# A change to a kernel

A Trainium2 kernel in raw Bass. Each change is traced through the code before it is run; then its result is given, and at the end why.

## The reference

~~~python
import numpy as np
import jax
import jax.numpy as jnp
def _softmax(x, axis=-1):
    return jax.nn.softmax(x, axis=axis)
def _gelu(x):
    return jax.nn.gelu(x, approximate=True)
def _silu(x):
    return jax.nn.silu(x)
def _sigmoid(x):
    return jax.nn.sigmoid(x)
def _layernorm(x, axis=-1, eps=1e-05):
    m = jnp.mean(x, axis=axis, keepdims=True)
    v = jnp.var(x, axis=axis, keepdims=True)
    return (x - m) / jnp.sqrt(v + eps)
def _scatter_add(tgt, idx, src, axis=0):
    return tgt.at[idx].add(src)
def _segment_sum(src, seg, n):
    return jax.ops.segment_sum(src, seg, n)
kernel_name = 'mk_xattn_ffn_d1_seqx_r4_f4103c'
def setup_inputs(seed: int=0):
    np.random.seed(seed)
    _w = jnp.asarray
    def _rec_inputs():
        import jax
        import jax.numpy as jnp
        _rk = jax.random.key(seed)
        x = -7.109e-05 + 0.9999 * jax.random.normal(jax.random.fold_in(_rk, 1), (4, 512, 512), jnp.float32)
        _lenS = 512 - jax.random.randint(jax.random.fold_in(_rk, 7), (4,), 0, max(1, 512 // 4) + 1, jnp.int32)
        _lenS2 = 512 - jax.random.randint(jax.random.fold_in(_rk, 8), (4,), 0, max(1, 512 // 4) + 1, jnp.int32)
        _ctx_512P = jax.random.normal(jax.random.fold_in(_rk, 11), (4, 16, 128), jnp.float32)
        _ctx_512c = jax.random.dirichlet(jax.random.fold_in(_rk, 511), 0.3 * jnp.ones((16,), jnp.float32), (4, 512))
        _ctx_512t = jnp.einsum('bsk,bkd->bsd', _ctx_512c, _ctx_512P)
        _ctx_512t = _ctx_512t * jax.lax.rsqrt(jnp.mean(jnp.square(_ctx_512t)) + 1e-12) * 0.953939
        ctx_512 = 2.81802e-05 + 1.00001 * (_ctx_512t + 0.3 * jax.random.normal(jax.random.fold_in(_rk, 611), (4, 512, 128), jnp.float32))
        return (x, ctx_512)
    x, ctx_512 = _rec_inputs()
    def _L0_xattn_setup():
        import jax, jax.numpy as jnp
        import numpy as np
        EPS = 1e-06
        IMAGE_DIMS = 512
        key = jax.random.key(seed)
        k1, k2, k3 = jax.random.split(key, 3)
        B, I, J, D = (16, 512, 512, 128)
        p = jax.random.normal(k1, (B, I, J), dtype=jnp.float32)
        k_v = jax.random.normal(k2, (B, J, D), dtype=jnp.float32)
        W_k = jax.random.normal(k3, (D, D), dtype=jnp.float32) * (1.0 / np.sqrt(D))
        b_k = jnp.zeros((D,), dtype=jnp.float32)
        ln_gamma = jnp.ones((J,), dtype=jnp.float32)
        ln_beta = jnp.zeros((J,), dtype=jnp.float32)
        return {'p': p, 'k_v': k_v, 'W_k': W_k, 'b_k': b_k, 'ln_gamma': ln_gamma, 'ln_beta': ln_beta}
    _L0_xattn_all = _L0_xattn_setup()
    _L0_xattn_in = {k: v for k, v in _L0_xattn_all.items() if k in ('W_k', 'b_k', 'ln_gamma', 'ln_beta')}
    del _L0_xattn_all
    def _L0_ffn_setup():
        import jax, jax.numpy as jnp
        import numpy as np
        TOP_K = 2
        key = jax.random.key(seed)
        ks = jax.random.split(key, 5)
        B, T, D, E, H = (4, 512, 512, 8, 352)
        s = 1.0 / np.sqrt(D)
        sh = 1.0 / np.sqrt(H)
        return {'x': jax.random.normal(ks[0], (B, T, D), dtype=jnp.float32), 'Wg': jax.random.normal(ks[1], (E, D), dtype=jnp.float32) * s, 'W1': jax.random.normal(ks[2], (E, H, D), dtype=jnp.float32) * s, 'W2': jax.random.normal(ks[3], (E, H, D), dtype=jnp.float32) * s, 'W3': jax.random.normal(ks[4], (E, D, H), dtype=jnp.float32) * sh}
    _L0_ffn_all = _L0_ffn_setup()
    _L0_ffn_in = {k: v for k, v in _L0_ffn_all.items() if k in ('Wg', 'W1', 'W2', 'W3')}
    del _L0_ffn_all
    return {'x': x, 'ctx_512': ctx_512, 'L0_xattn_W_k': _L0_xattn_in['W_k'], 'L0_xattn_b_k': _L0_xattn_in['b_k'], 'L0_xattn_ln_gamma': _L0_xattn_in['ln_gamma'], 'L0_xattn_ln_beta': _L0_xattn_in['ln_beta'], 'L0_ffn_Wg': _L0_ffn_in['Wg'], 'L0_ffn_W1': _L0_ffn_in['W1'], 'L0_ffn_W2': _L0_ffn_in['W2'], 'L0_ffn_W3': _L0_ffn_in['W3']}
def reference(x, ctx_512, L0_xattn_W_k, L0_xattn_b_k, L0_xattn_ln_gamma, L0_xattn_ln_beta, L0_ffn_Wg, L0_ffn_W1, L0_ffn_W2, L0_ffn_W3):
    import jax
    import jax.numpy as jnp
    def _L0_xattn_ref(p, k_v, W_k, b_k, ln_gamma, ln_beta):
        import jax, jax.numpy as jnp
        import numpy as np
        EPS = 1e-06
        IMAGE_DIMS = 512
        kv = k_v @ W_k.T + b_k
        out = jnp.einsum('bij,bjd->bid', p, kv)
        scale = IMAGE_DIMS ** (-0.5)
        sim = jnp.einsum('bid,bjd->bij', out, kv) * scale
        mu = jnp.mean(sim, axis=-1, keepdims=True)
        var = jnp.var(sim, axis=-1, keepdims=True)
        sim = (sim - mu) * jax.lax.rsqrt(var + EPS) * ln_gamma + ln_beta
        attn = jax.nn.softmax(sim, axis=-1)
        return attn
    def _L0_ffn_ref(x, Wg, W1, W2, W3):
        import jax, jax.numpy as jnp
        import numpy as np
        TOP_K = 2
        E = Wg.shape[0]
        scores = jnp.einsum('btd,ed->bte', x, Wg)
        topk_s, topk_i = jax.lax.top_k(scores, TOP_K)
        probs = jax.nn.softmax(topk_s, axis=-1)
        onehot = (topk_i[..., None] == jnp.arange(E)).astype(x.dtype)
        w = jnp.einsum('btk,btke->bte', probs, onehot)
        y = jnp.zeros_like(x)
        for e in range(E):
            h = jax.nn.silu(jnp.einsum('btd,hd->bth', x, W1[e])) * jnp.einsum('btd,hd->bth', x, W2[e])
            y = y + w[..., e:e + 1] * jnp.einsum('bth,dh->btd', h, W3[e])
        return y
    x = x + _L0_xattn_ref(_layernorm(x, axis=-1), ctx_512, L0_xattn_W_k, L0_xattn_b_k, L0_xattn_ln_gamma, L0_xattn_ln_beta)
    x = x + _L0_ffn_ref(_layernorm(x, axis=-1), L0_ffn_Wg, L0_ffn_W1, L0_ffn_W2, L0_ffn_W3)
    return x
_drawn_inputs = setup_inputs
def setup_inputs(seed=0):
    import zlib
    import numpy as np
    out = dict(_drawn_inputs(seed))
    spreads = {'L0_xattn_b_k': (0.0, 2.0),
     'L0_xattn_ln_gamma': (1.0, 0.6),
     'L0_xattn_ln_beta': (0.0, 2.0)}
    factors = {'ctx_512': 2.93, 'L0_xattn_W_k': 5.095}
    for name, (base, spread) in spreads.items():
        noise = np.random.default_rng([zlib.crc32(name.encode()), seed]).standard_normal(out[name].shape)
        drawn = base * np.exp(spread * noise) if base else spread * noise
        out[name] = jnp.asarray(drawn.astype(out[name].dtype))
    for name, factor in factors.items():
        out[name] = (out[name] * factor).astype(out[name].dtype)
    return out
~~~

## The kernel

This version passes the check below. Parts that the changes do not touch are left out, as marked.

~~~python
from contextlib import ExitStack
import numpy as np
import concourse.bass as bass
from concourse import mybir
ALU = mybir.AluOpType
ACT = mybir.ActivationFunctionType
F32, F16, BF16, I32, U32 = mybir.dt.float32, mybir.dt.float16, mybir.dt.bfloat16, mybir.dt.int32, mybir.dt.uint32
AX = mybir.AxisListType
P = 128
B, N, D = 4, 512, 512
C = 128
E, H = 8, 352
T = B * N
TPB = N // P
G = T // P
DC = D // P
HCH = [(0, 128), (128, 128), (256, 96)]
HC = len(HCH)
TOPK = 2
NT = (TOPK * T + E * (P - 1)) // P
NQ = NT + 1
ROW = D + 4
XEPS, SEPS = 1e-5, 1e-6
NTHR = T // P
W12N, W3N = DC * 2 * H, HC * D
WH = W12N // 2
RING = 4
WARM_GATHER = 28
NSCALE = 2.0 ** 10
WSCALE = 2.0 ** 15
def wait(eng, sem, value):
    if isinstance(value, int) and value <= 0:
        return
    eng.wait_ge(sem, value)
def build(nc, x, xT, ctxT, wkT, bk, gamma, beta, wgT, w12, w3, out):
    ctx = ExitStack()
    with ctx:
        def sb(name, shape, dt=F32):
            return ctx.enter_context(nc.sbuf_tensor(name, shape, dt))
        def sem(name):
            return ctx.enter_context(nc.semaphore(name))
        bank = [ctx.enter_context(nc.psum_tensor(f"bank{i}", [P, 512], F32)) for i in range(8)]
        n_table = nc.dram_tensor("n_table", [T, ROW], F32, kind="Internal").ap()
        Wp = sb("Wp", [P, E * 2 * W12N], F16)
        W3 = sb("W3", [P, E * W3N])
        wst = [W3[:, k * W12N:(k + 1) * W12N] for k in range(RING)]
# ... lines 47 to 57 left out
        kv_s = sb("kv_s", [P, N])
        kvg_s = sb("kvg_s", [P, N])
# ... lines 60 to 62 left out
        prod_s = sb("prod_s", [P, N])
        L_s = sb("L_s", [P, 2, N])
        x1_s = sb("x1_s", [P, 2, D])
        n_s = sb("n_s", [P, 2, D])
        nT_s = sb("nT_s", [P, 2, D])
        junk = sb("junk", [P, D])
        ident = sb("ident", [P, P])
        below = sb("below", [P, P], F16)
        ones16 = sb("ones16", [P, P], F16)
# ... lines 72 to 95 left out
        yinv = sb("yinv", [P, E])
# ... lines 97 to 119 left out
        wrow = sb("wrow", [P, G, 4])
# ... lines 121 to 134 left out
        tfree = sb("tfree", [P, 2 * NQ])
        gidx = sb("gidx", [P, NQ], U32)
        sidx = sb("sidx", [P, NQ], U32)
        gcol = sb("gcol", [P, 2], U32)
        scol = sb("scol", [P, 2], U32)
        ecol = sb("ecol", [P, NQ])
        ecoli = sb("ecoli", [P, NQ], I32)
        oh_r = xT_s[:, 0:G * TOPK * P // 2].bitcast(F16).rearrange("p (c r) -> p c r", r=P)
        oh_q = ctx_s[:, 0:G * TOPK * NQ // 2].bitcast(F16).rearrange("p (c q) -> p c q", q=NQ)
        cmp_t = beta_s[:, 0:NQ * E].rearrange("p (t e) -> p t e", e=E)
        zrow = prod_s
        w3junk = stage[:, 2 * W12N - W3N:2 * W12N - W3N // 2].bitcast(BF16)
        x_flat = x_s[:, :, :].rearrange("p a n -> p (a n)")
        ng = [x_flat[:, k * ROW:(k + 1) * ROW] for k in range(2)]
        nTm = [v[:, :].bitcast(F16) for v in (kvg_s, kv_s)]
        act_a = [L_s[:, k, 0:H] for k in range(2)]
        hid = [x1_s[:, k, 0:H] for k in range(2)]
        hT = [n_s[:, k, 0:HC * P].bitcast(F16).rearrange("p (k c m) -> p k (c m)", k=2, m=P) for k in range(2)]
        ym = [oT_s[:, :], kvj_s[:, :, :].rearrange("p a n -> p (a n)")]
        wm = sb("wm", [P, 2])
        wsel = sb("wsel", [P, 2])
        wmul = sb("wmul", [P, 2])
# ... lines 157 to 172 left out
        s_stn = [sem(f"s_stn{i}") for i in range(2)]
        s_wst = sem("s_wst")
# ... lines 175 to 181 left out
            sem(n) for n in ("s_bn", "s_mv", "s_va", "s_al", "s_S", "s_T", "s_L", "s_E", "s_ei", "s_x1")]
        s_xn, s_sq, s_vd, s_vr, s_rs, s_n, s_nTp, s_nT, s_scp, s_sc, s_top, s_ti = [
            sem(n) for n in ("s_xn", "s_sq", "s_vd", "s_vr", "s_rs", "s_n", "s_nTp", "s_nT", "s_scp", "s_sc", "s_top", "s_ti")]
        s_r = sem("s_r")
        s_oh, s_cntp, s_ohq, s_rq, s_ohr, s_tab, s_et = [
            sem(n) for n in ("s_oh", "s_cntp", "s_ohq", "s_rq", "s_ohr", "s_tab", "s_et")]
        s_idx = sem("s_idx")
        s_ng = [sem(f"s_ng{i}") for i in range(2)]
        s_mTp, s_mT, s_ml, s_ap, s_a, s_bp, s_h, s_hTp, s_hT, s_hl, s_yp, s_y, s_ws, s_wm = [
            sem(n) for n in ("s_mTp", "s_mT", "s_ml", "s_ap", "s_a", "s_bp", "s_h", "s_hTp", "s_hT", "s_hl", "s_yp", "s_y", "s_ws", "s_wm")]
        s_sct, s_gc, s_scc = sem("s_sct"), sem("s_gc"), sem("s_scc")
        NCONST = 15
        def hold(eng, site, *waits):
            for s, v in waits:
                wait(eng, s, v)
            if all(isinstance(v, int) for _, v in waits):
                return
            if eng is nc.vector or eng.engine == nc.vector.engine:
                eng.memset(spare_v[:, site:site + 1], 0.0)
            else:
                eng.tensor_tensor(spare_p[0:1, site:site + 1], half[0:1, :], half[0:1, :], ALU.add)
        def lag(b, i, k):
            while k > i:
                b, i = b - 1, i + TPB
            return b, i - k
        def lead(b, i, k=1):
            return (b, i + k) if i + k < TPB else (b + 1, i + k - TPB)
        def real(b):
            return 0 <= b < B
        def body_slots(b):
            return [(b - 1, TPB - 1)] + [(b, i) for i in range(TPB - 1)]
        def batches(slot, after=None, weights=None):
            for b in range(B + 1):
                for q, (b_, i) in enumerate(body_slots(b)):
                    slot(b_, i)
                    if weights:
                        weights(TPB * b + q)
                if after:
                    after(b)
        def g_of(b, i):
            return b * TPB + i
        FIRST, PAIRS = 3, (NT - 2 - 3) // 2
        def expert_tiles(eng, body):
            for t in range(FIRST):
                body(t // 2, t % 2)
            with eng.Fori(FIRST // 2, FIRST // 2 + PAIRS) as j:
                body(j, 1)
                body(j + 1, 0)
            for t in range(FIRST + 2 * PAIRS, NT + 1):
                body(t // 2, t % 2)
        def second(j, r):
            return isinstance(j, int) and (j, r) == (0, 1)
        def exists(t):
            return not isinstance(t, int) or 0 <= t < NT
        block = ctx.enter_context(nc.Block())
        @block.sync
        def _(eng):
# ... lines 239 to 253 left out
            def load_w3(e):
                first = min(E - 1, RING + (e * W3N + W3N - 1) // W12N)
                eng.wait_ge(s_lo, 2 * first + 2)
                eng.dma_start(W3[:, e * W3N:(e + 1) * W3N], w3[e]).then_inc(s_w3[e], 16)
# ... lines 258 to 272 left out
            def slot(b, i):
# ... lines 274 to 277 left out
                if real(b1):
                    g = g_of(b1, i1)
                    eng.wait_ge(s_x1, g + 1)
                    eng.dma_start(orows[bass.ds(g, 1)].rearrange("a p d -> (a p) d"), x1_s[:, i1 % 2, :]).then_inc(s_stx[i1 % 2], 16)
                    if real(b1 + 1):
                        eng.dma_start(x_s[:, i1, :], xrows[bass.ds(g + TPB, 1)].rearrange("a p d -> (a p) d")).then_inc(s_xl[i1], 16)
                    eng.wait_ge(s_n, g + 1)
                    eng.dma_start(nrows[bass.ds(g, 1), :, 0:D].rearrange("a p d -> (a p) d"), n_s[:, i1 % 2, :]).then_inc(s_stn[i1 % 2], 16)
            def router_store(b):
                if b == 0:
                    return
                eng.wait_ge(s_w2, b)
                eng.wait_ge(s_wi, b)
                eng.dma_start(nrows[bass.ds((b - 1) * TPB, TPB), :, D:ROW].rearrange("g p k -> p g k"),
                              wrow[:, bass.ds((b - 1) * TPB, TPB), :]).then_inc(s_wst, 16)
            batches(slot, router_store, weights)
            for e in range(5, E):
                load_w3(e)
            eng.wait_ge(s_zr, 1)
            eng.dma_start(out[T:T + P, :], zrow[:, :]).then_inc(s_zst, 16)
            eng.wait_ge(s_sct, 16 * NT)
        @block.gpsimd
        def _(eng):
            eng.memset(ident[:, :], 0.0).then_inc(s_const, 1)
# ... lines 302 to 322 left out
            def norm(b, i):
# ... lines 324 to 328 left out
                eng.wait_ge(s_vr, g + 1)
                wait(eng, s_n, g - 1)
                eng.tensor_tensor(rstd[:, k:k + 1], vr[:, k:k + 1], half[:, :], ALU.pow).then_inc(s_rs, 1)
                hold(eng, 0, (s_rs, g + 1), (s_stn[k], 16 * (b * TPB // 2 + i // 2)), (s_nTp, g - 1))
                eng.tensor_scalar(n_s[:, k, :], x1_s[:, k, :], xneg[:, k:k + 1], rstd[:, k:k + 1], ALU.add, ALU.mult).then_inc(s_n, 1)
            def gamma_keys(b):
                eng.wait_ge(s_kvc, b + 1)
                wait(eng, s_ngam, 2)
                wait(eng, s_S, TPB * b)
                eng.tensor_tensor(kvg_s[:, :], kv_s[:, :], gam_s[:, :], ALU.mult).then_inc(s_kvg, 1)
# ... lines 339 to 364 left out
                eng.wait_ge(s_stn[i], 16 * G // 2)
            eng.wait_ge(s_wst, 16 * B)
            eng.wait_ge(s_zst, 16)
            def gather(j, r):
                t = 2 * j + r
                if not exists(t):
                    return
                wait(eng, s_mTp, t - 1)
                wait(eng, s_ws, t - 1)
                wait(eng, s_wm, t - 1)
                eng.tensor_copy(gcol[:, r:r + 1], gidx[:, bass.ds(t, 1)]).then_inc(s_gc, 1)
                hold(eng, 1, (s_gc, t + 1))
                eng.indirect_dma_start(out=ng[r], out_offset=None, in_=n_table,
                                       in_offset=bass.IndirectOffsetOnAxis(ap=gcol[:, r:r + 1], axis=0)).then_inc(s_ng[r], 16)
            def body(j, r):
                gather(j + 1, r)
                t = 2 * j + r - 1
                if exists(t):
                    eng.tensor_copy(scol[:, 1 - r:2 - r], sidx[:, bass.ds(t, 1)]).then_inc(s_scc, 1)
                    hold(eng, 2, (s_scc, t + 1), (s_y, t + 1), (s_sct, 16 * t))
                    eng.indirect_dma_start(out=out, out_offset=bass.IndirectOffsetOnAxis(ap=scol[:, 1 - r:2 - r], axis=0),
                                           in_=ym[1 - r], in_offset=None, compute_op=ALU.add).then_inc(s_sct, 16)
            gather(0, 0)
            gather(0, 1)
            eng.wait_ge(s_w3s, 1)
            eng.tensor_tensor(w3rs[:, :], w3sum[:, :], half[:, 0:1].to_broadcast([P, E]), ALU.pow).then_inc(s_w3r, 1)
            eng.wait_ge(s_idx, 2)
            expert_tiles(eng, body)
        @block.scalar
        def _(eng):
            eng.wait_ge(s_const, 4)
# ... lines 396 to 405 left out
            def o_evac(b):
                eng.wait_ge(s_op, b + 1)
                wait(eng, s_S, TPB * b)
                wait(eng, s_prod, b)
                eng.activation(oT_s[:, :], bank[1][:, :], ACT.Copy).then_inc(s_o, 1)
# ... lines 411 to 416 left out
            def slot(b, i):
# ... lines 418 to 437 left out
                    wait(eng, s_sq, g)
                    eng.activation(junk[:, :], x1_s[:, k, :], ACT.Square, bias=xneg[:, k:k + 1],
                                   accum_out=ssq[:, k:k + 1]).then_inc(s_sq, 1)
                if i == 2 and real(b + 1):
                    o_evac(b + 1)
                if i == 3 and real(b + 2):
                    kv_evac(b + 2)
# ... lines 445 to 456 left out
            def weights(n):
                if n // 2 + 1 < E:
                    squares(n // 2 + 1, n % 2)
                k, h = n // 2 - 1, n % 2
                if 0 <= k < E:
                    eng.wait_ge(s_wsc, k + 1)
                    eng.activation(Wp[:, 2 * k * W12N + h * WH:2 * k * W12N + (h + 1) * WH], wst[k % RING][:, h * WH:(h + 1) * WH],
                                   ACT.Copy, scale=wscale[:, k:k + 1]).then_inc(s_hi, 1)
# ... lines 465 to 473 left out
                wait(eng, s_w3q, e)
                eng.activation(w3junk, W3[:, e * W3N:(e + 1) * W3N], ACT.Square, accum_out=w3sq[:, e:e + 1]).then_inc(s_w3q, 1)
            eng.activation(spare_a[:, 1:2], half[:, :], ACT.Silu)
            def mT_evac(j, r):
                t = 2 * j + r
                if exists(t):
                    eng.wait_ge(s_mTp, t + 1)
                    wait(eng, s_bp, t - 1)
                    eng.activation(nTm[r][:, 0:D], bank[5][:, :], ACT.Copy, scale=NSCALE).then_inc(s_mT, 1)
            def w3_high(t, r, e, c):
                if not exists(t):
                    return
                wait(eng, s_yp, t - 1)
                eng.activation(w3p[r][:, c * D:(c + 1) * D], W3[:, bass.ds(e * W3N + c * D, D)], ACT.Copy,
                               scale=w3sc[:, bass.ds(e, 1)]).then_inc(s_w3h, 1)
            def tile(j, r):
                t = 2 * j + r
                j1, r1 = j + (1 if r else 0), 1 - r
                e = None
                if exists(t):
                    e = eng.value_load(ecoli[0:1, bass.ds(t, 1)], min_val=0, max_val=E - 1)
                    eng.wait_ge(s_ap, t + 1)
                    wait(eng, s_h, t - 1)
                    eng.activation(act_a[r], bank[r][:, 0:H], ACT.Silu, scale=winv[:, bass.ds(e, 1)]).then_inc(s_a, 1)
                if exists(t - 1):
                    eng.wait_ge(s_hTp, t)
                    wait(eng, s_yp, t - 2)
                    eng.activation(hT[1 - r][:, 0, :], bank[6][:, 0:HC * P], ACT.Copy).then_inc(s_hT, 1)
                w3_high(t, r, e, 0)
                w3_high(t, r, e, 1)
                if not second(j1, r1):
                    mT_evac(j1, r1)
                w3_high(t, r, e, 2)
                if exists(t - 1):
                    eng.wait_ge(s_yp, t)
                    eng.wait_ge(s_wm, t)
                    wait(eng, s_sct, 16 * (t - 2))
                    eng.activation(ym[1 - r], bank[4 if r else 7][:, :], ACT.Copy, scale=wm[:, 1 - r:2 - r]).then_inc(s_y, 1)
            eng.wait_ge(s_et, 1)
            eng.wait_ge(s_tab, 1)
            eng.wait_ge(s_winv, 2 * E)
            mT_evac(0, 0)
            mT_evac(0, 1)
            eng.wait_ge(s_w3sc, 1)
            expert_tiles(eng, tile)
        @block.vector
        def _(eng):
            def centre_keys(b):
                eng.wait_ge(s_kv, b + 1)
                eng.tensor_scalar(kneg[:, :], ksum[:, :], -1.0 / N, None, ALU.mult).then_inc(s_kneg, 1)
                eng.wait_ge(s_kneg, b + 1)
                eng.tensor_scalar(kv_s[:, :], kv_s[:, :], kneg[:, 0:1], None, ALU.add).then_inc(s_kvc, 1)
            def gram_copy(b):
                eng.wait_ge(s_Gp, b + 1)
                wait(eng, s_ogp, b)
                eng.tensor_scalar(G_s[:, :], bank[0][:, 0:C], 1.0 / N, None, ALU.mult).then_inc(s_G, 1)
# ... lines 530 to 580 left out
            def weights(n):
                if n % 2 == 1 and 0 <= (n - 1) // 2 < E:
                    weight_scale((n - 1) // 2)
                k, h = (n - 3) // 2, (n - 3) % 2
                if 0 <= k < E:
                    eng.wait_ge(s_hi, 2 * k + h + 1)
                    cols = slice(h * WH, (h + 1) * WH)
                    high = Wp[:, 2 * k * W12N:(2 * k + 1) * W12N]
                    low = Wp[:, (2 * k + 1) * W12N:(2 * k + 2) * W12N]
                    eng.scalar_tensor_tensor(low[:, cols], wst[k % RING][:, cols], wscale[:, k:k + 1], high[:, cols],
                                             ALU.mult, ALU.subtract).then_inc(s_lo, 1)
            def slot(b, i):
# ... lines 593 to 621 left out
                    gram_copy(b + 1)
                n = TPB * (b + 1) + i - (TPB - 1)
                weights(n)
                if i == 3 and real(b + 2):
                    centre_keys(b + 2)
                b3, i3 = lag(b, i, 3)
                if real(b3):
# ... lines 629 to 699 left out
            def w3_scale():
                eng.wait_ge(s_w3qp, 1)
                eng.tensor_tensor(w3sum[:, :], bank[4][:, 0:E], guard[:, :], ALU.max).then_inc(s_w3s, 1)
                eng.wait_ge(s_w3r, 1)
                eng.tensor_scalar(w3sc[:, :], w3rs[:, :], WSCALE, None, ALU.mult).then_inc(s_w3sc, 1)
                eng.reciprocal(w3rec[:, :], w3rs[:, :]).then_inc(s_w3rec, 1)
                eng.wait_ge(s_winv, 2 * E)
                eng.scalar_tensor_tensor(yinv[:, :], winv[:, :], 2.0 ** 28, winv[:, :], ALU.mult, ALU.mult).then_inc(s_yt, 1)
                eng.wait_ge(s_yt, 1)
                eng.wait_ge(s_w3rec, 1)
                eng.tensor_tensor(yinv[:, :], yinv[:, :], w3rec[:, :], ALU.mult).then_inc(s_yinv, 1)
            def w3_low(t, r, e, c):
                if not exists(t):
                    return
                eng.wait_ge(s_w3h, HC * t + c + 1)
                eng.scalar_tensor_tensor(w3p[r][:, W3N + c * D:W3N + (c + 1) * D], W3[:, bass.ds(e * W3N + c * D, D)],
                                         w3sc[:, bass.ds(e, 1)], w3p[r][:, c * D:(c + 1) * D], ALU.mult, ALU.subtract).then_inc(s_w3l, 1)
            def low_rows(j, r):
                t = 2 * j + r
                if not exists(t):
                    return
                eng.wait_ge(s_mT, t + 1)
                eng.scalar_tensor_tensor(nTm[r][:, D:2 * D], bank[5][:, :], NSCALE, nTm[r][:, 0:D], ALU.mult,
                                         ALU.subtract).then_inc(s_ml, 1)
            def tile(j, r):
                t = 2 * j + r
                e = None
                if exists(t):
                    e = eng.value_load(ecoli[0:1, bass.ds(t, 1)], min_val=0, max_val=E - 1)
                    eng.wait_ge(s_ng[r], 16 * (j + 1))
                    wait(eng, s_wm, t)
                    eng.tensor_scalar(wsel[:, :], ng[r][:, D + 2:D + 4], ecol[:, bass.ds(t, 1)], yinv[:, bass.ds(e, 1)],
                                      ALU.is_equal, ALU.mult).then_inc(s_ws, 1)
                    hold(eng, 7, (s_ws, t + 1), (s_y, t - 1))
                    eng.tensor_tensor_reduce(wmul[:, :], wsel[:, :], ng[r][:, D:D + 2], 1.0, 0.0, ALU.mult, ALU.add,
                                             wm[:, r:r + 1]).then_inc(s_wm, 1)
                if exists(t - 1):
                    eng.wait_ge(s_hT, t)
                    eng.tensor_tensor(hT[1 - r][:, 1, :], bank[6][:, 0:HC * P], hT[1 - r][:, 0, :], ALU.subtract).then_inc(s_hl, 1)
                w3_low(t, r, e, 0)
                if exists(t):
                    eng.wait_ge(s_a, t + 1)
                    eng.wait_ge(s_bp, t + 1)
                    wait(eng, s_hTp, t - 1)
                    eng.scalar_tensor_tensor(hid[r], bank[2 + r][:, 0:H], winvh[:, bass.ds(e, 1)], act_a[r], ALU.mult, ALU.mult).then_inc(s_h, 1)
                    if not second(j + (1 if r else 0), 1 - r):
                        low_rows(j + (1 if r else 0), 1 - r)
                w3_low(t, r, e, 1)
                w3_low(t, r, e, 2)
            eng.wait_ge(s_et, 1)
            low_rows(0, 0)
            low_rows(0, 1)
            w3_scale()
            eng.wait_ge(s_yinv, 1)
            expert_tiles(eng, tile)
        @block.tensor
        def _(eng):
            def warm(moving, times):
                for _ in range(times):
                    eng.matmul(bank[7][:, 0:moving.shape[-1]], ones16[:, :], moving, start=True, stop=True)
# ... lines 760 to 865 left out
                mm = eng.matmul(bank[2][:, 0:NQ], oh_r[:, c, :], oh_q[:, c, :], start=(c == 0), stop=(c == G * TOPK - 1))
            mm.then_inc(s_tab, 1)
            warm(oh[:, :, :, :].rearrange("p g k e -> p (g k e)"), WARM_GATHER)
            def turn_rows(j, r):
                if not exists(2 * j + r):
                    return
                t = 2 * j + r
                eng.wait_ge(s_ng[r], 16 * (j + 1))
                wait(eng, s_mT, t)
                wait(eng, s_ml, t)
                for c in range(DC):
                    mm = eng.transpose(bank[5][:, c * P:(c + 1) * P], ng[r][:, c * P:(c + 1) * P], ident[:, :])
                mm.then_inc(s_mTp, 1)
            def up(e, which, r):
                for c in range(DC):
                    n_high, n_low = [nTm[r][:, k * D + c * P:k * D + (c + 1) * P] for k in range(2)]
                    w_high, w_low = [Wp[:, bass.ds(e * (2 * W12N) + (k * W12N + (2 * c + which) * H), H)] for k in range(2)]
                    for k, (n_, w_) in enumerate(((n_high, w_high), (n_high, w_low), (n_low, w_high))):
                        mm = eng.matmul(bank[2 * which + r][:, 0:H], n_, w_, start=(c == 0 and k == 0),
                                        stop=(c == DC - 1 and k == 2))
                return mm
            def tile(j, r):
                t = 2 * j + r
                if exists(t):
                    e = eng.value_load(ecoli[0:1, bass.ds(t, 1)], min_val=0, max_val=E - 1)
                    eng.wait_ge(s_ml, t + 1)
                    wait(eng, s_a, t - 1)
                    up(e, 0, r).then_inc(s_ap, 1)
                if exists(t - 1):
                    eng.wait_ge(s_h, t)
                    wait(eng, s_hl, t - 1)
                    for c, (h0, n) in enumerate(HCH):
                        mm = eng.transpose(bank[6][0:n, c * P:(c + 1) * P], hid[1 - r][:, h0:h0 + n], ident[:, :])
                    mm.then_inc(s_hTp, 1)
                if exists(t):
                    wait(eng, s_h, t - 1)
                    up(e, 1, r).then_inc(s_bp, 1)
                if not second(j + (1 if r else 0), 1 - r):
                    turn_rows(j + (1 if r else 0), 1 - r)
                if exists(t - 1):
                    eng.wait_ge(s_w3l, HC * t)
                    eng.wait_ge(s_hl, t)
                    wait(eng, s_y, t - 2)
                    for c, (h0, n) in enumerate(HCH):
                        h_high, h_low = [hT[1 - r][0:n, k, c * P:(c + 1) * P] for k in range(2)]
                        w_high, w_low = [w3p[1 - r][0:n, k * W3N + c * D:k * W3N + (c + 1) * D] for k in range(2)]
                        for k, (h_, w_) in enumerate(((h_high, w_high), (h_low, w_high), (h_high, w_low))):
                            mm = eng.matmul(bank[4 if r else 7][:, :], h_, w_, start=(c == 0 and k == 0),
                                            stop=(c == HC - 1 and k == 2))
                    mm.then_inc(s_yp, 1)
            eng.wait_ge(s_et, 1)
            eng.wait_ge(s_lo, 2 * E)
            turn_rows(0, 0)
            turn_rows(0, 1)
            eng.wait_ge(s_w3q, E)
            eng.matmul(bank[4][:, 0:E], ones[:, :], w3sq[:, :], start=True, stop=True).then_inc(s_w3qp, 1)
            expert_tiles(eng, tile)
def kernel(x, ctx_512, L0_xattn_W_k, L0_xattn_b_k, L0_xattn_ln_gamma, L0_xattn_ln_beta, L0_ffn_Wg, L0_ffn_W1, L0_ffn_W2, L0_ffn_W3):
    import concourse.bacc as bacc
    from concourse.bass_utils import run_bass_kernel_spmd
    def chunks(a):
        return np.ascontiguousarray(a.reshape(-1, P, a.shape[-1]).transpose(1, 0, 2))
# ... lines 928 to 940 left out
        "w12": np.stack([chunks(w12[e].reshape(D, 2 * H)).reshape(P, DC * 2 * H) for e in range(E)]),
        "w3": np.stack([chunks(np.concatenate([w3t[e], np.zeros((HC * P - H, D), w3t.dtype)])).reshape(P, W3N) for e in range(E)]),
    }
    nc = bacc.Bacc("TRN2", target_bir_lowering=False, num_devices=1)
    aps = [nc.dram_tensor(f"in_{k}", v.shape, F32, kind="ExternalInput").ap() for k, v in arrays.items()]
    out = nc.dram_tensor("out_0", [T + P, D], F32, kind="ExternalOutput").ap()
    build(nc, *aps, out)
# ... lines 948 to 950 left out
~~~

## The check

Each version is built for the chip and then run in the instruction-level simulator with its race detector on. The run must end, and the outputs must be finite and agree with the reference within bounds. A version can fail by a data race, a semaphore race, a deadlock, NaN or inf, wrong values, a read of memory that it has not written, or a refusal by the build. The simulator fills memory that was never written with NaN and refuses most reads of bytes that still belong to an earlier tile. The race detector takes semaphore waits and drains, with what follows from them, as order. Queue order serves between TensorE's matmuls and transposes, except in the row-tile case below; on another engine it does not order a compute instruction's write after an earlier compute instruction's read, whatever the distance. It also counts as data races, when nothing orders them, two engines on one PSUM bank and 32-partition quadrant, reads included; two matmuls from different row tiles of one tiling mode into one bank and quadrant; and two Pool instructions in which different Q7 cores both read or both write the same 16 partitions, the cores being counted from each operand's start partition. A wait on an engine's compute instruction covers its earlier compute instructions. Most reads of SBUF or PSUM bytes last written under another tensor's name are refused, padding included.

## Change 1, to the kernel above

~~~diff
--- before.py
+++ after.py
@@ -19,7 +19,7 @@
 TOPK = 2
 NT = (TOPK * T + E * (P - 1)) // P
 NQ = NT + 1
-ROW = D + 4
+ROW = 2 * D + 8
 XEPS, SEPS = 1e-5, 1e-6
 NTHR = T // P
 W12N, W3N = DC * 2 * H, HC * D
@@ -40,7 +40,7 @@
         def sem(name):
             return ctx.enter_context(nc.semaphore(name))
         bank = [ctx.enter_context(nc.psum_tensor(f"bank{i}", [P, 512], F32)) for i in range(8)]
-        n_table = nc.dram_tensor("n_table", [T, ROW], F32, kind="Internal").ap()
+        n_table = nc.dram_tensor("n_table", [T, ROW], F16, kind="Internal").ap()
         Wp = sb("Wp", [P, E * 2 * W12N], F16)
         W3 = sb("W3", [P, E * W3N])
         wst = [W3[:, k * W12N:(k + 1) * W12N] for k in range(RING)]
@@ -65,6 +65,7 @@
         x1_s = sb("x1_s", [P, 2, D])
         n_s = sb("n_s", [P, 2, D])
         nT_s = sb("nT_s", [P, 2, D])
+        row_s = sb("row_s", [P, 2, 2 * D], F16)
         junk = sb("junk", [P, D])
         ident = sb("ident", [P, P])
         below = sb("below", [P, P], F16)
@@ -135,8 +136,6 @@
         tfree = sb("tfree", [P, 2 * NQ])
         gidx = sb("gidx", [P, NQ], U32)
         sidx = sb("sidx", [P, NQ], U32)
-        gcol = sb("gcol", [P, 2], U32)
-        scol = sb("scol", [P, 2], U32)
         ecol = sb("ecol", [P, NQ])
         ecoli = sb("ecoli", [P, NQ], I32)
         oh_r = xT_s[:, 0:G * TOPK * P // 2].bitcast(F16).rearrange("p (c r) -> p c r", r=P)
@@ -145,8 +144,10 @@
         zrow = prod_s
         w3junk = stage[:, 2 * W12N - W3N:2 * W12N - W3N // 2].bitcast(BF16)
         x_flat = x_s[:, :, :].rearrange("p a n -> p (a n)")
-        ng = [x_flat[:, k * ROW:(k + 1) * ROW] for k in range(2)]
-        nTm = [v[:, :].bitcast(F16) for v in (kvg_s, kv_s)]
+        ng = [x_flat[:, k * (ROW // 2):(k + 1) * (ROW // 2)] for k in range(3)]
+        ng16 = [v.bitcast(F16)[:, 0:2 * D] for v in ng]
+        meta = [v[:, D:D + 4] for v in ng]
+        nTm = [v[:, :].bitcast(F16) for v in (kvg_s, kv_s, prod_s)]
         act_a = [L_s[:, k, 0:H] for k in range(2)]
         hid = [x1_s[:, k, 0:H] for k in range(2)]
         hT = [n_s[:, k, 0:HC * P].bitcast(F16).rearrange("p (k c m) -> p k (c m)", k=2, m=P) for k in range(2)]
@@ -182,14 +183,16 @@
             sem(n) for n in ("s_bn", "s_mv", "s_va", "s_al", "s_S", "s_T", "s_L", "s_E", "s_ei", "s_x1")]
         s_xn, s_sq, s_vd, s_vr, s_rs, s_n, s_nTp, s_nT, s_scp, s_sc, s_top, s_ti = [
             sem(n) for n in ("s_xn", "s_sq", "s_vd", "s_vr", "s_rs", "s_n", "s_nTp", "s_nT", "s_scp", "s_sc", "s_top", "s_ti")]
+        s_rh, s_rl = sem("s_rh"), sem("s_rl")
         s_r = sem("s_r")
         s_oh, s_cntp, s_ohq, s_rq, s_ohr, s_tab, s_et = [
             sem(n) for n in ("s_oh", "s_cntp", "s_ohq", "s_rq", "s_ohr", "s_tab", "s_et")]
         s_idx = sem("s_idx")
-        s_ng = [sem(f"s_ng{i}") for i in range(2)]
-        s_mTp, s_mT, s_ml, s_ap, s_a, s_bp, s_h, s_hTp, s_hT, s_hl, s_yp, s_y, s_ws, s_wm = [
-            sem(n) for n in ("s_mTp", "s_mT", "s_ml", "s_ap", "s_a", "s_bp", "s_h", "s_hTp", "s_hT", "s_hl", "s_yp", "s_y", "s_ws", "s_wm")]
-        s_sct, s_gc, s_scc = sem("s_sct"), sem("s_gc"), sem("s_scc")
+        s_ng = [sem(f"s_ng{i}") for i in range(3)]
+        s_nt = [sem(f"s_nt{i}") for i in range(3)]
+        s_ap, s_a, s_bp, s_h, s_hTp, s_hT, s_hl, s_yp, s_y, s_ws, s_wm = [
+            sem(n) for n in ("s_ap", "s_a", "s_bp", "s_h", "s_hTp", "s_hT", "s_hl", "s_yp", "s_y", "s_ws", "s_wm")]
+        s_sct = sem("s_sct")
         NCONST = 15
         def hold(eng, site, *waits):
             for s, v in waits:
@@ -220,19 +223,8 @@
                     after(b)
         def g_of(b, i):
             return b * TPB + i
-        FIRST, PAIRS = 3, (NT - 2 - 3) // 2
-        def expert_tiles(eng, body):
-            for t in range(FIRST):
-                body(t // 2, t % 2)
-            with eng.Fori(FIRST // 2, FIRST // 2 + PAIRS) as j:
-                body(j, 1)
-                body(j + 1, 0)
-            for t in range(FIRST + 2 * PAIRS, NT + 1):
-                body(t // 2, t % 2)
-        def second(j, r):
-            return isinstance(j, int) and (j, r) == (0, 1)
-        def exists(t):
-            return not isinstance(t, int) or 0 <= t < NT
+        def ybank(t):
+            return bank[7] if t % 2 else bank[4]
         block = ctx.enter_context(nc.Block())
         @block.sync
         def _(eng):
@@ -281,20 +273,27 @@
                     eng.dma_start(orows[bass.ds(g, 1)].rearrange("a p d -> (a p) d"), x1_s[:, i1 % 2, :]).then_inc(s_stx[i1 % 2], 16)
                     if real(b1 + 1):
                         eng.dma_start(x_s[:, i1, :], xrows[bass.ds(g + TPB, 1)].rearrange("a p d -> (a p) d")).then_inc(s_xl[i1], 16)
-                    eng.wait_ge(s_n, g + 1)
-                    eng.dma_start(nrows[bass.ds(g, 1), :, 0:D].rearrange("a p d -> (a p) d"), n_s[:, i1 % 2, :]).then_inc(s_stn[i1 % 2], 16)
+                b2, i2 = lag(b, i, 2)
+                if real(b2):
+                    g = g_of(b2, i2)
+                    eng.wait_ge(s_rl, g + 1)
+                    eng.dma_start(nrows[bass.ds(g, 1), :, 0:2 * D].rearrange("a p d -> (a p) d"), row_s[:, i2 % 2, :]).then_inc(s_stn[i2 % 2], 16)
             def router_store(b):
                 if b == 0:
                     return
                 eng.wait_ge(s_w2, b)
                 eng.wait_ge(s_wi, b)
-                eng.dma_start(nrows[bass.ds((b - 1) * TPB, TPB), :, D:ROW].rearrange("g p k -> p g k"),
-                              wrow[:, bass.ds((b - 1) * TPB, TPB), :]).then_inc(s_wst, 16)
+                eng.dma_start(nrows[bass.ds((b - 1) * TPB, TPB), :, 2 * D:ROW].rearrange("g p k -> p g k"),
+                              wrow[:, bass.ds((b - 1) * TPB, TPB), :].bitcast(F16)).then_inc(s_wst, 16)
             batches(slot, router_store, weights)
             for e in range(5, E):
                 load_w3(e)
             eng.wait_ge(s_zr, 1)
             eng.dma_start(out[T:T + P, :], zrow[:, :]).then_inc(s_zst, 16)
+            for t in range(NT):
+                eng.wait_ge(s_ng[t % 3], 16 * (t // 3 + 1))
+                wait(eng, s_bp, t - 2)
+                eng.dma_start_transpose(nTm[t % 3].rearrange("p (c m) -> p c m", m=P), ng16[t % 3]).then_inc(s_nt[t % 3], 16)
             eng.wait_ge(s_sct, 16 * NT)
         @block.gpsimd
         def _(eng):
@@ -329,7 +328,7 @@
                 eng.wait_ge(s_vr, g + 1)
                 wait(eng, s_n, g - 1)
                 eng.tensor_tensor(rstd[:, k:k + 1], vr[:, k:k + 1], half[:, :], ALU.pow).then_inc(s_rs, 1)
-                hold(eng, 0, (s_rs, g + 1), (s_stn[k], 16 * (b * TPB // 2 + i // 2)), (s_nTp, g - 1))
+                hold(eng, 0, (s_rs, g + 1), (s_rl, g - 1), (s_nTp, g - 1))
                 eng.tensor_scalar(n_s[:, k, :], x1_s[:, k, :], xneg[:, k:k + 1], rstd[:, k:k + 1], ALU.add, ALU.mult).then_inc(s_n, 1)
             def gamma_keys(b):
                 eng.wait_ge(s_kvc, b + 1)
@@ -365,31 +364,24 @@
                 eng.wait_ge(s_stn[i], 16 * G // 2)
             eng.wait_ge(s_wst, 16 * B)
             eng.wait_ge(s_zst, 16)
-            def gather(j, r):
-                t = 2 * j + r
-                if not exists(t):
+            def gather(t):
+                if t >= NT:
                     return
-                wait(eng, s_mTp, t - 1)
-                wait(eng, s_ws, t - 1)
-                wait(eng, s_wm, t - 1)
-                eng.tensor_copy(gcol[:, r:r + 1], gidx[:, bass.ds(t, 1)]).then_inc(s_gc, 1)
-                hold(eng, 1, (s_gc, t + 1))
-                eng.indirect_dma_start(out=ng[r], out_offset=None, in_=n_table,
-                                       in_offset=bass.IndirectOffsetOnAxis(ap=gcol[:, r:r + 1], axis=0)).then_inc(s_ng[r], 16)
-            def body(j, r):
-                gather(j + 1, r)
-                t = 2 * j + r - 1
-                if exists(t):
-                    eng.tensor_copy(scol[:, 1 - r:2 - r], sidx[:, bass.ds(t, 1)]).then_inc(s_scc, 1)
-                    hold(eng, 2, (s_scc, t + 1), (s_y, t + 1), (s_sct, 16 * t))
-                    eng.indirect_dma_start(out=out, out_offset=bass.IndirectOffsetOnAxis(ap=scol[:, 1 - r:2 - r], axis=0),
-                                           in_=ym[1 - r], in_offset=None, compute_op=ALU.add).then_inc(s_sct, 16)
-            gather(0, 0)
-            gather(0, 1)
+                wait(eng, s_nt[t % 3], 16 * (t // 3))
+                wait(eng, s_wm, t - 2)
+                eng.indirect_dma_start(out=ng[t % 3].bitcast(F16), out_offset=None, in_=n_table,
+                                       in_offset=bass.IndirectOffsetOnAxis(ap=gidx[:, t:t + 1], axis=0)).then_inc(s_ng[t % 3], 16)
+            for t in range(3):
+                gather(t)
             eng.wait_ge(s_w3s, 1)
             eng.tensor_tensor(w3rs[:, :], w3sum[:, :], half[:, 0:1].to_broadcast([P, E]), ALU.pow).then_inc(s_w3r, 1)
             eng.wait_ge(s_idx, 2)
-            expert_tiles(eng, body)
+            for t in range(NT):
+                gather(t + 3)
+                eng.wait_ge(s_y, t + 1)
+                wait(eng, s_sct, 16 * t)
+                eng.indirect_dma_start(out=out, out_offset=bass.IndirectOffsetOnAxis(ap=sidx[:, t:t + 1], axis=0),
+                                       in_=ym[t % 2], in_offset=None, compute_op=ALU.add).then_inc(s_sct, 16)
         @block.scalar
         def _(eng):
             eng.wait_ge(s_const, 4)
@@ -438,6 +430,12 @@
                     wait(eng, s_sq, g)
                     eng.activation(junk[:, :], x1_s[:, k, :], ACT.Square, bias=xneg[:, k:k + 1],
                                    accum_out=ssq[:, k:k + 1]).then_inc(s_sq, 1)
+                b2, i2 = lag(b, i, 2)
+                if real(b2):
+                    g, k = g_of(b2, i2), i2 % 2
+                    eng.wait_ge(s_n, g + 1)
+                    wait(eng, s_stn[k], 16 * (g // 2))
+                    eng.activation(row_s[:, k, 0:D], n_s[:, k, :], ACT.Copy, scale=NSCALE).then_inc(s_rh, 1)
                 if i == 2 and real(b + 1):
                     o_evac(b + 1)
                 if i == 3 and real(b + 2):
@@ -474,48 +472,35 @@
                 wait(eng, s_w3q, e)
                 eng.activation(w3junk, W3[:, e * W3N:(e + 1) * W3N], ACT.Square, accum_out=w3sq[:, e:e + 1]).then_inc(s_w3q, 1)
             eng.activation(spare_a[:, 1:2], half[:, :], ACT.Silu)
-            def mT_evac(j, r):
-                t = 2 * j + r
-                if exists(t):
-                    eng.wait_ge(s_mTp, t + 1)
-                    wait(eng, s_bp, t - 1)
-                    eng.activation(nTm[r][:, 0:D], bank[5][:, :], ACT.Copy, scale=NSCALE).then_inc(s_mT, 1)
-            def w3_high(t, r, e, c):
-                if not exists(t):
-                    return
+            def w3_high(t, e, c):
+                r = t % 2
                 wait(eng, s_yp, t - 1)
                 eng.activation(w3p[r][:, c * D:(c + 1) * D], W3[:, bass.ds(e * W3N + c * D, D)], ACT.Copy,
                                scale=w3sc[:, bass.ds(e, 1)]).then_inc(s_w3h, 1)
-            def tile(j, r):
-                t = 2 * j + r
-                j1, r1 = j + (1 if r else 0), 1 - r
-                e = None
-                if exists(t):
-                    e = eng.value_load(ecoli[0:1, bass.ds(t, 1)], min_val=0, max_val=E - 1)
+            def tile(t):
+                r = t % 2
+                if t < NT:
+                    e = eng.value_load(ecoli[0:1, t:t + 1], min_val=0, max_val=E - 1)
                     eng.wait_ge(s_ap, t + 1)
                     wait(eng, s_h, t - 1)
                     eng.activation(act_a[r], bank[r][:, 0:H], ACT.Silu, scale=winv[:, bass.ds(e, 1)]).then_inc(s_a, 1)
-                if exists(t - 1):
+                if t > 0:
                     eng.wait_ge(s_hTp, t)
                     wait(eng, s_yp, t - 2)
                     eng.activation(hT[1 - r][:, 0, :], bank[6][:, 0:HC * P], ACT.Copy).then_inc(s_hT, 1)
-                w3_high(t, r, e, 0)
-                w3_high(t, r, e, 1)
-                if not second(j1, r1):
-                    mT_evac(j1, r1)
-                w3_high(t, r, e, 2)
-                if exists(t - 1):
+                if t < NT:
+                    for c in range(HC):
+                        w3_high(t, e, c)
+                if t > 0:
                     eng.wait_ge(s_yp, t)
                     eng.wait_ge(s_wm, t)
                     wait(eng, s_sct, 16 * (t - 2))
-                    eng.activation(ym[1 - r], bank[4 if r else 7][:, :], ACT.Copy, scale=wm[:, 1 - r:2 - r]).then_inc(s_y, 1)
+                    eng.activation(ym[1 - r], ybank(t - 1)[:, :], ACT.Copy, scale=wm[:, 1 - r:2 - r]).then_inc(s_y, 1)
             eng.wait_ge(s_et, 1)
-            eng.wait_ge(s_tab, 1)
             eng.wait_ge(s_winv, 2 * E)
-            mT_evac(0, 0)
-            mT_evac(0, 1)
             eng.wait_ge(s_w3sc, 1)
-            expert_tiles(eng, tile)
+            for t in range(NT + 1):
+                tile(t)
         @block.vector
         def _(eng):
             def centre_keys(b):
@@ -622,6 +607,12 @@
                     gram_copy(b + 1)
                 n = TPB * (b + 1) + i - (TPB - 1)
                 weights(n)
+                b2, i2 = lag(b, i, 2)
+                if real(b2):
+                    g, k = g_of(b2, i2), i2 % 2
+                    eng.wait_ge(s_rh, g + 1)
+                    eng.scalar_tensor_tensor(row_s[:, k, D:2 * D], n_s[:, k, :], NSCALE, row_s[:, k, 0:D], ALU.mult,
+                                             ALU.subtract).then_inc(s_rl, 1)
                 if i == 3 and real(b + 2):
                     centre_keys(b + 2)
                 b3, i3 = lag(b, i, 3)
@@ -708,50 +699,39 @@
                 eng.wait_ge(s_yt, 1)
                 eng.wait_ge(s_w3rec, 1)
                 eng.tensor_tensor(yinv[:, :], yinv[:, :], w3rec[:, :], ALU.mult).then_inc(s_yinv, 1)
-            def w3_low(t, r, e, c):
-                if not exists(t):
-                    return
+            def w3_low(t, e, c):
+                r = t % 2
                 eng.wait_ge(s_w3h, HC * t + c + 1)
                 eng.scalar_tensor_tensor(w3p[r][:, W3N + c * D:W3N + (c + 1) * D], W3[:, bass.ds(e * W3N + c * D, D)],
                                          w3sc[:, bass.ds(e, 1)], w3p[r][:, c * D:(c + 1) * D], ALU.mult, ALU.subtract).then_inc(s_w3l, 1)
-            def low_rows(j, r):
-                t = 2 * j + r
-                if not exists(t):
-                    return
-                eng.wait_ge(s_mT, t + 1)
-                eng.scalar_tensor_tensor(nTm[r][:, D:2 * D], bank[5][:, :], NSCALE, nTm[r][:, 0:D], ALU.mult,
-                                         ALU.subtract).then_inc(s_ml, 1)
-            def tile(j, r):
-                t = 2 * j + r
-                e = None
-                if exists(t):
-                    e = eng.value_load(ecoli[0:1, bass.ds(t, 1)], min_val=0, max_val=E - 1)
-                    eng.wait_ge(s_ng[r], 16 * (j + 1))
+            def tile(t):
+                r = t % 2
+                if t < NT:
+                    e = eng.value_load(ecoli[0:1, t:t + 1], min_val=0, max_val=E - 1)
+                    eng.wait_ge(s_ng[t % 3], 16 * (t // 3 + 1))
                     wait(eng, s_wm, t)
-                    eng.tensor_scalar(wsel[:, :], ng[r][:, D + 2:D + 4], ecol[:, bass.ds(t, 1)], yinv[:, bass.ds(e, 1)],
+                    eng.tensor_scalar(wsel[:, :], meta[t % 3][:, 2:4], ecol[:, t:t + 1], yinv[:, bass.ds(e, 1)],
                                       ALU.is_equal, ALU.mult).then_inc(s_ws, 1)
-                    hold(eng, 7, (s_ws, t + 1), (s_y, t - 1))
-                    eng.tensor_tensor_reduce(wmul[:, :], wsel[:, :], ng[r][:, D:D + 2], 1.0, 0.0, ALU.mult, ALU.add,
+                    eng.wait_ge(s_ws, t + 1)
+                    wait(eng, s_y, t - 1)
+                    eng.tensor_tensor_reduce(wmul[:, :], wsel[:, :], meta[t % 3][:, 0:2], 1.0, 0.0, ALU.mult, ALU.add,
                                              wm[:, r:r + 1]).then_inc(s_wm, 1)
-                if exists(t - 1):
+                if t > 0:
                     eng.wait_ge(s_hT, t)
                     eng.tensor_tensor(hT[1 - r][:, 1, :], bank[6][:, 0:HC * P], hT[1 - r][:, 0, :], ALU.subtract).then_inc(s_hl, 1)
-                w3_low(t, r, e, 0)
-                if exists(t):
+                if t < NT:
+                    w3_low(t, e, 0)
                     eng.wait_ge(s_a, t + 1)
                     eng.wait_ge(s_bp, t + 1)
                     wait(eng, s_hTp, t - 1)
                     eng.scalar_tensor_tensor(hid[r], bank[2 + r][:, 0:H], winvh[:, bass.ds(e, 1)], act_a[r], ALU.mult, ALU.mult).then_inc(s_h, 1)
-                    if not second(j + (1 if r else 0), 1 - r):
-                        low_rows(j + (1 if r else 0), 1 - r)
-                w3_low(t, r, e, 1)
-                w3_low(t, r, e, 2)
+                    w3_low(t, e, 1)
+                    w3_low(t, e, 2)
             eng.wait_ge(s_et, 1)
-            low_rows(0, 0)
-            low_rows(0, 1)
             w3_scale()
             eng.wait_ge(s_yinv, 1)
-            expert_tiles(eng, tile)
+            for t in range(NT + 1):
+                tile(t)
         @block.tensor
         def _(eng):
             def warm(moving, times):
@@ -866,43 +846,32 @@
                 mm = eng.matmul(bank[2][:, 0:NQ], oh_r[:, c, :], oh_q[:, c, :], start=(c == 0), stop=(c == G * TOPK - 1))
             mm.then_inc(s_tab, 1)
             warm(oh[:, :, :, :].rearrange("p g k e -> p (g k e)"), WARM_GATHER)
-            def turn_rows(j, r):
-                if not exists(2 * j + r):
-                    return
-                t = 2 * j + r
-                eng.wait_ge(s_ng[r], 16 * (j + 1))
-                wait(eng, s_mT, t)
-                wait(eng, s_ml, t)
+            def up(e, which, t):
+                r, rows = t % 2, nTm[t % 3]
                 for c in range(DC):
-                    mm = eng.transpose(bank[5][:, c * P:(c + 1) * P], ng[r][:, c * P:(c + 1) * P], ident[:, :])
-                mm.then_inc(s_mTp, 1)
-            def up(e, which, r):
-                for c in range(DC):
-                    n_high, n_low = [nTm[r][:, k * D + c * P:k * D + (c + 1) * P] for k in range(2)]
+                    n_high, n_low = [rows[:, k * D + c * P:k * D + (c + 1) * P] for k in range(2)]
                     w_high, w_low = [Wp[:, bass.ds(e * (2 * W12N) + (k * W12N + (2 * c + which) * H), H)] for k in range(2)]
                     for k, (n_, w_) in enumerate(((n_high, w_high), (n_high, w_low), (n_low, w_high))):
                         mm = eng.matmul(bank[2 * which + r][:, 0:H], n_, w_, start=(c == 0 and k == 0),
                                         stop=(c == DC - 1 and k == 2))
                 return mm
-            def tile(j, r):
-                t = 2 * j + r
-                if exists(t):
-                    e = eng.value_load(ecoli[0:1, bass.ds(t, 1)], min_val=0, max_val=E - 1)
-                    eng.wait_ge(s_ml, t + 1)
+            def tile(t):
+                r = t % 2
+                if t < NT:
+                    e = eng.value_load(ecoli[0:1, t:t + 1], min_val=0, max_val=E - 1)
+                    eng.wait_ge(s_nt[t % 3], 16 * (t // 3 + 1))
                     wait(eng, s_a, t - 1)
-                    up(e, 0, r).then_inc(s_ap, 1)
-                if exists(t - 1):
+                    up(e, 0, t).then_inc(s_ap, 1)
+                if t > 0:
                     eng.wait_ge(s_h, t)
                     wait(eng, s_hl, t - 1)
                     for c, (h0, n) in enumerate(HCH):
                         mm = eng.transpose(bank[6][0:n, c * P:(c + 1) * P], hid[1 - r][:, h0:h0 + n], ident[:, :])
                     mm.then_inc(s_hTp, 1)
-                if exists(t):
+                if t < NT:
                     wait(eng, s_h, t - 1)
-                    up(e, 1, r).then_inc(s_bp, 1)
-                if not second(j + (1 if r else 0), 1 - r):
-                    turn_rows(j + (1 if r else 0), 1 - r)
-                if exists(t - 1):
+                    up(e, 1, t).then_inc(s_bp, 1)
+                if t > 0:
                     eng.wait_ge(s_w3l, HC * t)
                     eng.wait_ge(s_hl, t)
                     wait(eng, s_y, t - 2)
@@ -910,16 +879,16 @@
                         h_high, h_low = [hT[1 - r][0:n, k, c * P:(c + 1) * P] for k in range(2)]
                         w_high, w_low = [w3p[1 - r][0:n, k * W3N + c * D:k * W3N + (c + 1) * D] for k in range(2)]
                         for k, (h_, w_) in enumerate(((h_high, w_high), (h_low, w_high), (h_high, w_low))):
-                            mm = eng.matmul(bank[4 if r else 7][:, :], h_, w_, start=(c == 0 and k == 0),
+                            mm = eng.matmul(ybank(t - 1)[:, :], h_, w_, start=(c == 0 and k == 0),
                                             stop=(c == HC - 1 and k == 2))
                     mm.then_inc(s_yp, 1)
             eng.wait_ge(s_et, 1)
             eng.wait_ge(s_lo, 2 * E)
-            turn_rows(0, 0)
-            turn_rows(0, 1)
+            eng.wait_ge(s_idx, 2)
             eng.wait_ge(s_w3q, E)
             eng.matmul(bank[4][:, 0:E], ones[:, :], w3sq[:, :], start=True, stop=True).then_inc(s_w3qp, 1)
-            expert_tiles(eng, tile)
+            for t in range(NT + 1):
+                tile(t)
 def kernel(x, ctx_512, L0_xattn_W_k, L0_xattn_b_k, L0_xattn_ln_gamma, L0_xattn_ln_beta, L0_ffn_Wg, L0_ffn_W1, L0_ffn_W2, L0_ffn_W3):
     import concourse.bacc as bacc
     from concourse.bass_utils import run_bass_kernel_spmd
@@ -941,7 +910,7 @@
         "w12": np.stack([chunks(w12[e].reshape(D, 2 * H)).reshape(P, DC * 2 * H) for e in range(E)]),
         "w3": np.stack([chunks(np.concatenate([w3t[e], np.zeros((HC * P - H, D), w3t.dtype)])).reshape(P, W3N) for e in range(E)]),
     }
-    nc = bacc.Bacc("TRN2", target_bir_lowering=False, num_devices=1)
+    nc = bacc.Bacc("TRN2", target_bir_lowering=False, num_devices=1, dynamic_dma_scratch_size=8192)
     aps = [nc.dram_tensor(f"in_{k}", v.shape, F32, kind="ExternalInput").ap() for k, v in arrays.items()]
     out = nc.dram_tensor("out_0", [T + P, D], F32, kind="ExternalOutput").ap()
     build(nc, *aps, out)
~~~

### Trace

1. Diff in order.
 - `ROW` becomes 1032, and `n_table` becomes F16 [2048, 1032].
 - `row_s` [128, 2, 1024] F16 is added; `gcol` and `scol` go.
 - `ng` has three slots of 516 f32 in `x_s`, with views `ng16` and `meta`. `nTm` gains a third slot on `prod_s`.
 - Added semaphores: `s_rh`, `s_rl`, a third `s_ng`, three `s_nt`. Removed: `s_mTp`, `s_mT`, `s_ml`, `s_gc`, `s_scc`.
 - `Fori` gives way to static loops; `ybank` names banks 4 and 7.
 - Sync: row store at lag 2 from `row_s`, `wrow` bitcast to F16, then 39 DMA transposes.
 - Pool: `norm` waits on `s_rl`; gathers and scatters index with `gidx` and `sidx` directly.
 - Scalar and vector: high and low row halves at lag 2; `mT_evac` and `low_rows` go; `s_tab` wait goes.
 - Tensor: `turn_rows` goes, `s_idx` wait arrives.
 - Build: `dynamic_dma_scratch_size=8192`.

2. Sizes. NT = (4096 + 1016)//128 = 39 and NQ = 40. Three `ng` slots need 1548 f32; `x_s` is indexed over TPB = 4 chunks of 512, so 2048. `ng16` is f16 columns 0..1023 and `meta` is f32 columns 512..515, which is f16 1024..1031. Those match the two store ranges `0:2 * D` and `2 * D:ROW`. `wrow` [.., 4] f32 bitcast gives 8 f16. `nTm` is 1024 f16 per slot, matching eight 128-column chunks.

3. Space. `row_s` adds 4096 bytes per partition, two 8-byte columns leave, and the DMA scratch is set to 8192, where the Trainium skill's SBUF page gives a 16 KiB scratch. The growth is covered; the total cannot be formed.

4. Row pipeline, g = 0, 2, 15. Does scalar overwrite `row_s[:, k, 0:D]` while the store still reads? It waits `s_stn[k]` >= 16*(g//2): g = 0 no wait, g = 2 waits 16 (store of g = 0), g = 15 waits 112, the seven earlier odd stores. Vector writes the low half after `s_rh` >= g + 1, so it inherits that wait. Sync stores after `s_rl` >= g + 1, which covers both halves. Pool rewrites `n_s` for g after `s_rl` >= g - 1, so both readers of g - 2 are finished; `s_nTp` covers the tensor reader. Store increments on one `s_stn[k]` never overlap, since the rewrite of the slot needs the earlier store. Closed.

5. Does lag 2 reach every row? Slots run from (-1,3) to (4,2). (4,0) gives (3,2) and (4,1) gives (3,3), so all 16 rows are stored and Pool's final 16*8 per slot is met.

6. Could scalar and vector stall each other at lag 2? Vector's low half for g waits on scalar's high half, which needs `s_n` for g, hence `s_vr`. Vector's `weights(n)` waits on what scalar emits at n - 1. `x_stats`, most of `norm` and parts of `slot` are left out, so the exact place of `vr` cannot be fixed. In the printed part no edge leads from `s_n` of g to a later vector instruction. No cycle is visible.

7. Numeric range. A normalised row of 512 is at most about 22.7; times 1024 it is about 23,200, below the f16 limit. The high/low subtraction equals the former one made after transposing, so values are unchanged.

8. Gather slots, t = 0, 3, 20, 38. t = 3 waits `s_nt[0]` >= 16 and `s_wm` >= 1: the transpose and both `meta` reads of tile 0 are done (`s_wm` covers the earlier `wsel` read). t = 20 waits `s_nt[2]` >= 96, six transposes (2..17), and `s_wm` >= 18. t = 38 waits `s_nt[2]` >= 192 and `s_wm` >= 36. Each names tile t - 3. Each `s_ng` slot has one DMA in flight. Closed by `wait(eng, s_nt[t % 3], ...)`.

9. Transposes. t = 3 waits `s_ng[0]` >= 32 and `s_bp` >= 1: `up(e, 1, 0)` has finished and covers the earlier `up(e, 0, 0)`. t = 38 waits `s_bp` >= 36, tile 35. Output chunk c row p column m is row m, element c*128 + p, so c < 4 are high halves and c >= 4 low halves, as `up` slices at k*D + c*P.

10. Is `prod_s` still being stored as `zrow` when tile 2 lands there? Pool waits `s_zst` >= 16 before any gather, and sync waits `s_ng[2]` before that transpose. Ordered. `kvg_s`, `kv_s` and all of `x_s`, including columns 1536..1547 of chunk 3, are read on the way to x1. Pool's `s_stn` waits follow `s_rl`, `s_n` and x1 for all 16 rows.

11. Transpose legality. The issuer is sync, the type is 2-byte, there are 128 partitions, and the destination is SBUF. All transposes come from one queue, so the skill's DMA page's warning about two transposing streams is not met. That page also lists 32-byte SBUF alignment. Slot 1 of `ng16` starts 2064 bytes into `x_s`, and 2064 = 64*32 + 16. Relative to an aligned base the source is off by 16; slot 2, at 4128, is aligned. The page does not say whether the rule covers the source or only the destination, nor that a build tests it. Destinations start at whole tensors. This stays open as a build-refusal or value risk.

12. F16 labels on `wrow` bits: the low half of an f32 probability can look like an f16 NaN. Both moves are same-type copies and no engine computes on those bytes as f16; `meta` reads f32. A finiteness check applied to DMA bytes would object; nothing printed shows one. This is a small open risk.

13. Removed waits. Scalar's `s_tab`: its first tile write waits `s_ap` >= 1, and tensor issues that after the `s_tab` matmul. Tensor's `s_ng` wait in `turn_rows`: `up` now waits `s_nt`, which follows the gather; the `w3sq` matmul into bank 4 now sits behind `s_idx` >= 2. The index table code is left out, so `s_idx` rests on Pool's own identical wait.

14. Expert tiles. Bank r is rewritten after `s_a` >= t - 1, bank 2 + r after `s_h` >= t - 1, bank 6 after `s_hl` >= t - 1, and `ybank` after `s_y` >= t - 2. Each names the previous user of that bank. First use of bank 4 for y in tile 1 waits `s_w3l` >= 3, issued after `w3_scale` read the bank. `wm[r]` waits `s_y` >= t - 1, and `ym` waits `s_sct` >= 16*(t - 2).

15. Deadlock. Pool step t gathers t + 3, needing the transpose and `wm` of t, then waits for y of t. `wm` of t needs y of t - 2, whose `ym` needs scatter t - 4, issued earlier. The last trip t = 39 only drains tile 38, and sync ends at `s_sct` 624. No cycle.

16. Forecast. The slot, bank and semaphore counts all close. The riskiest new access is the transpose into `nTm[t % 3]`, closed by `wait(eng, s_bp, t - 2)` and the `s_ng` wait. The source offset of slot 1 is the main remaining doubt, then the f16 view of the weights. A pass is the likelier result.

Verdict before the run: it passes the check (chance of passing: 66 in 100).

### Result

The version produced NaN or inf.

~~~text
NonfiniteError: wrow has 29 nan elements, 0.7080078125%
~~~

## Trying a fix

Step 12 names this fault. One `router_store` moves 128 partitions * `TPB` 4 * 8 halves = 4096 elements of `wrow`; 29 of them, 0.708%, are F16 NaN patterns. The gather from F16 `n_table` repeats the slip, so table, store and gather must be F32.

~~~diff
--- before.py
+++ after.py
@@ -20,5 +20,5 @@
 NT = (TOPK * T + E * (P - 1)) // P
 NQ = NT + 1
-ROW = 2 * D + 8
+ROW = D + 4
 XEPS, SEPS = 1e-5, 1e-6
 NTHR = T // P
@@ -41,5 +41,5 @@
             return ctx.enter_context(nc.semaphore(name))
         bank = [ctx.enter_context(nc.psum_tensor(f"bank{i}", [P, 512], F32)) for i in range(8)]
-        n_table = nc.dram_tensor("n_table", [T, ROW], F16, kind="Internal").ap()
+        n_table = nc.dram_tensor("n_table", [T, ROW], F32, kind="Internal").ap()
         Wp = sb("Wp", [P, E * 2 * W12N], F16)
         W3 = sb("W3", [P, E * W3N])
@@ -66,5 +66,6 @@
         n_s = sb("n_s", [P, 2, D])
         nT_s = sb("nT_s", [P, 2, D])
-        row_s = sb("row_s", [P, 2, 2 * D], F16)
+        row_s = sb("row_s", [P, 2, D])
+        row16 = [row_s[:, k, :].bitcast(F16) for k in range(2)]
         junk = sb("junk", [P, D])
         ident = sb("ident", [P, P])
@@ -145,5 +146,5 @@
         w3junk = stage[:, 2 * W12N - W3N:2 * W12N - W3N // 2].bitcast(BF16)
         x_flat = x_s[:, :, :].rearrange("p a n -> p (a n)")
-        ng = [x_flat[:, k * (ROW // 2):(k + 1) * (ROW // 2)] for k in range(3)]
+        ng = [x_flat[:, k * ROW:(k + 1) * ROW] for k in range(3)]
         ng16 = [v.bitcast(F16)[:, 0:2 * D] for v in ng]
         meta = [v[:, D:D + 4] for v in ng]
@@ -278,5 +279,5 @@
                     g = g_of(b2, i2)
                     eng.wait_ge(s_rl, g + 1)
-                    eng.dma_start(nrows[bass.ds(g, 1), :, 0:2 * D].rearrange("a p d -> (a p) d"), row_s[:, i2 % 2, :]).then_inc(s_stn[i2 % 2], 16)
+                    eng.dma_start(nrows[bass.ds(g, 1), :, 0:D].rearrange("a p d -> (a p) d"), row_s[:, i2 % 2, :]).then_inc(s_stn[i2 % 2], 16)
             def router_store(b):
                 if b == 0:
@@ -284,6 +285,6 @@
                 eng.wait_ge(s_w2, b)
                 eng.wait_ge(s_wi, b)
-                eng.dma_start(nrows[bass.ds((b - 1) * TPB, TPB), :, 2 * D:ROW].rearrange("g p k -> p g k"),
-                              wrow[:, bass.ds((b - 1) * TPB, TPB), :].bitcast(F16)).then_inc(s_wst, 16)
+                eng.dma_start(nrows[bass.ds((b - 1) * TPB, TPB), :, D:ROW].rearrange("g p k -> p g k"),
+                              wrow[:, bass.ds((b - 1) * TPB, TPB), :]).then_inc(s_wst, 16)
             batches(slot, router_store, weights)
             for e in range(5, E):
@@ -370,5 +371,5 @@
                 wait(eng, s_nt[t % 3], 16 * (t // 3))
                 wait(eng, s_wm, t - 2)
-                eng.indirect_dma_start(out=ng[t % 3].bitcast(F16), out_offset=None, in_=n_table,
+                eng.indirect_dma_start(out=ng[t % 3], out_offset=None, in_=n_table,
                                        in_offset=bass.IndirectOffsetOnAxis(ap=gidx[:, t:t + 1], axis=0)).then_inc(s_ng[t % 3], 16)
             for t in range(3):
@@ -436,5 +437,5 @@
                     eng.wait_ge(s_n, g + 1)
                     wait(eng, s_stn[k], 16 * (g // 2))
-                    eng.activation(row_s[:, k, 0:D], n_s[:, k, :], ACT.Copy, scale=NSCALE).then_inc(s_rh, 1)
+                    eng.activation(row16[k][:, 0:D], n_s[:, k, :], ACT.Copy, scale=NSCALE).then_inc(s_rh, 1)
                 if i == 2 and real(b + 1):
                     o_evac(b + 1)
@@ -612,5 +613,5 @@
                     g, k = g_of(b2, i2), i2 % 2
                     eng.wait_ge(s_rh, g + 1)
-                    eng.scalar_tensor_tensor(row_s[:, k, D:2 * D], n_s[:, k, :], NSCALE, row_s[:, k, 0:D], ALU.mult,
+                    eng.scalar_tensor_tensor(row16[k][:, D:2 * D], n_s[:, k, :], NSCALE, row16[k][:, 0:D], ALU.mult,
                                              ALU.subtract).then_inc(s_rl, 1)
                 if i == 3 and real(b + 2):
~~~

Weights now travel as F32. A pair of finite F16 values never forms an F32 NaN or inf, since that needs the upper half's exponent bits all ones. `ng16` excludes the weight columns, so the transposes see only real halves. Sizes, slots and semaphores are unchanged. The expert phase had not yet run; slot 1's source, at 2064 bytes into `x_s`, and the transpose layout remain the risks. A pass is likelier. Chance of passing: 77 in 100.

The patched version passed the check.

The pass confirms that the F32 table, stores and gather satisfy the check; on a chip the patched version was not run. The patch only quiets the check: the same 2064 bytes per row move between the same addresses under the same waits, so no overlap and no part of the change is given up. The gather's hunk was not tested alone. The pass also shows that slot 1's source offset is not refused by the build or the simulator.

## Why change 1 failed

The checker looks for NaN in a DMA's source under the type of its view, even when no engine computes in that type. Read as f16, the low half of an f32 weight is nearly random, and it is a NaN or infinity when its five exponent bits are all ones, about 1 in 32. Before the change `wrow` went out as F32, so no half was read on its own.

The Trainium skill's DMA page treats a cast as differing source and destination types and a plain copy as memcpy, so a chip would likely move the same bits in either version (not run).

The trace in hindsight. Step 12 found the place, "the low half of an f32 probability can look like an f16 NaN", then let it go because "A finiteness check applied to DMA bytes would object; nothing printed shows one". The check lists "NaN or inf" as a failure without limiting it to what an engine computes.

The step also did no arithmetic. One store carries 128 × 4 × 2 = 1024 low halves of weights, and at about 1 in 32 some 32 such patterns were to be expected, so the risk was not "small". Step 16 then ranked it below the alignment doubt.

Step 11's doubt did not decide the result. The patched version keeps the same slot 1 offset, 516 × 4 = 2064 bytes, 16 past a 32-byte boundary relative to the start of `x_s`. Whether the DMA page's alignment rule covers that source on a chip remains open (not run).

To carry over. When a DMA moves f32 data under an f16 view, count how many low halves will have an all-ones exponent, because this checker tests the DMA's source for NaN in the viewed type. Finite f16 pairs carried as f32 cannot form such a pattern.
